# A change to a kernel

A Trainium2 kernel in raw Bass. Each change is traced through the code before it is run; then its result is given, and at the end why.

## The inputs

From the reference program:

~~~python
kernel_name = 'mk_flamingo_gated_d2_seqx_r8_3fdc34'
~~~

The reference program's inputs, by name, type and shape:

~~~text
x: float32 [4, 256, 256]
itok_BxS_13_99985: int32 [4, 256]
ctx_2048: float32 [4, 256, 256]
mask_BxSxS2_ff0: float32 [4, 256, 256]
g_xattn: float32 [2]
g_ffn: float32 [2]
L0_ffn_w_gate: float32 [1024, 256]
L0_ffn_w_up: float32 [1024, 256]
L0_ffn_w_down: float32 [256, 1024]
L1_xattn_wq: float32 [256, 256]
L1_xattn_bq: float32 [256]
L1_xattn_wk: float32 [256, 256]
L1_xattn_bk: float32 [256]
L1_xattn_wv: float32 [256, 256]
L1_xattn_bv: float32 [256]
L1_xattn_wo: float32 [256, 256]
L1_xattn_bo: float32 [256]
L1_ffn_positions: int32 [2, 128]
L1_ffn_ln1_w: float32 [256]
L1_ffn_ln2_w: float32 [256]
L1_ffn_q_w: float32 [3072, 256]
L1_ffn_kv_w: float32 [4160, 256]
L1_ffn_o_w: float32 [256, 2048]
L1_ffn_gate_w: float32 [16, 256]
L1_ffn_w1: float32 [16, 352, 256]
L1_ffn_w2: float32 [16, 256, 176]
L1_ffn_sh_gu_w: float32 [704, 256]
L1_ffn_sh_down_w: float32 [256, 352]
~~~

## The kernel

This version passes the check below. Parts that the changes do not touch are left out, as marked.

~~~python
import concourse.bass as bass
from concourse import mybir
from contextlib import ExitStack
P = 128
B, S, D = 4, 256, 256
T = B * S // P
TB = S // P
C = D // P
E0 = 4
VOCAB = 12500
F0 = 1024
FC = F0 // P
# ... lines 13 to 29 left out
def flamingo(nc, x, itok, ctxT, mask, gates, w_gate, w_up, w_down, wq, wkT, wvT, wo, bq, bk, bv, bo,
             ln1c, ln2c, qwT, kwT, vwT, owT, gate_wT, w_moe, ident_d, tri_d, sel_d, out):
# ... lines 32 to 34 left out
    with ctx:
# ... lines 36 to 42 left out
        armK = sb("armK", [P, 16384])
# ... lines 44 to 46 left out
        keysT = armK[:, 0:8192].bitcast(fp16).rearrange("p (b k j n) -> p b k j n", b=B, k=XH // 2, j=2)
        bkb = armK[:, 8192:8448]
        stage = armK[:, 9216:10240].bitcast(fp16).rearrange("p (w n) -> p w n", w=2)
        kstage, qstage = stage[:, 0, :], stage[:, 1, :]
        temps = armK[:, 10240:16384]
# ... lines 52 to 62 left out
        sel = armK[0:3 * E1, 14336:14336 + ROUTED * P // 2].bitcast(bf16)
        wTb = armK[0:3 * E1, 15744:15744 + T * P // 2].bitcast(bf16)
        xT2 = armK[:, 12288:14336].bitcast(fp16).rearrange("p (k c n) -> p k c n", k=2, c=C)
# ... lines 66 to 81 left out
        for n in range(PIECES):
            PLACES["k", n] = (armK, PIECE * n), (armK, PIECE * (n - 1) if n else 8192)
            PLACES["q", n] = (armK, 4096 + PIECE * n), (armK, 4096 + PIECE * (n - 1))
            PLACES["v", n] = (armR, 16896 + PIECE * n), (armR, 16896 + PIECE * (n - 1)) if n else (xw8, 0)
            PLACES["o", n] = ((armK, 9216 + PIECE * n) if n < 3 else (armR, 19968),
                              (armK, 9216 + PIECE * (n - 1) if n else 7168))
# ... lines 88 to 160 left out
        xwc = sb("xwc", [P, 4, 4])
        cc = sb("cc", [P, T, 8])
        mxC, nmC = sb("mxC", [P, 2, XH]), sb("nmC", [P, 2, XH])
        rdC = sb("rdC", [P, XH])
        mxD, nmD, rsD, riD = (sb(n, [P, 2, 2]) for n in ("mxD", "nmD", "rsD", "riD"))
        lg = sb("lg", [P, 2, 8, E1])
        lw = sb("lw", [P, 2, 3 * E1], bf16)
        wqo = hid[:, 0:4, :].rearrange("p (k c) n -> p k c n", k=2)
        diag = hid[:, 4:6, :].rearrange("p a (i n) -> p (a i) n", i=2)
        bank = [ctx.enter_context(nc.psum_tensor(f"bank{i}", [P, 512], f32)) for i in range(8)]
        def halfs(i):
            return bank[i][:, :].bitcast(bf16)
        names = ("x0 x1 tok gates ctx wkv consts raw biases wqo tri ln gw sel qw kw vw ow ow_last").split()
        ld = {n: sem("ld_" + n) for n in names}
        ld_mask = [sem(f"ld_mask{i}") for i in range(2)]
        ld_moe = [sem(f"ld_moe{i}") for i in range(len(LOADS))]
        st_out = sem("st_out")
        vec_step, pow_in, pow_out = sem("vec_step"), sem("pow_in"), sem("pow_out")
        (identb_ready, tg_ready, ones_ready, vaug_zero, kproj, keys_staged, keys_T, keysT_ready, stage_zero, keys_zero, vproj, v_ready, wabs_ready,
         wsum_ready, ternary_ready, xwb_ready, xwT_psum, xwT_ready, diag_ready, swb_psum, swb_ready) = (
            sem(n) for n in ("identb_ready tg_ready ones_ready vaug_zero kproj keys_staged keys_T keysT_ready stage_zero keys_zero vproj v_ready "
                             "wabs_ready wsum_ready ternary_ready xwb_ready xwT_psum xwT_ready diag_ready swb_psum "
                             "swb_ready").split())
        a_h, a_hTp, a_hTs, a_z, a_zsel, a_th, a_gu, a_guTp, a_guTs, a_y, a_x1 = (
            sem("a_" + n) for n in "h hTp hTs z zsel th gu guTp guTs y x1".split())
        b_xq, b_xqTp, b_xqTs, b_gu, b_th, b_p, b_q, b_qTp, b_qTs, b_d, b_x2 = (
            sem("b_" + n) for n in "xq xqTp xqTs gu th p q qTp qTs d x2".split())
        (c_xq, c_xqTp, c_xqTs, c_qp, c_q, c_qTp, c_qTs, c_s, c_sm, c_nm, c_p, c_pTp, c_pTs, c_pv, c_pvs, c_oT, c_o,
         c_oqTp, c_oqTs, c_op, c_x3) = (
            sem("c_" + n) for n in "xq xqTp xqTs qp q qTp qTs s sm nm p pTp pTs pv pvs oT o oqTp oqTs op x3".split())
        (d_h, d_xn, d_vo, d_vofree, d_qkp, d_qs, d_s, d_sm, d_nm, d_e, d_p, d_pTp, d_pTs, d_a, d_as) = (
            sem("d_" + n) for n in "h xn vo vofree qkp qs s sm nm e p pTp pTs a as".split())
        (e_x2, e_x2Tp, e_x2Ts, e_lg, e_lgs, e_ex, e_w, e_wTp, e_wTs, e_gu, e_wb, e_th, e_gud, e_act, e_dn, e_acc, e_yT,
         e_yt, e_out, e_prod, e_hi) = (
            sem("e_" + n) for n in "x2 x2Tp x2Ts lg lgs ex w wTp wTs gu wb th gud act dn acc yT yt out prod hi".split())
        w_hi, w_lo, d_xT2, d_qh, d_ah, trib_ready, d_op, d_added = (sem(n) for n in "w_hi w_lo d_xT2 d_qh d_ah trib_ready d_op d_added".split())
        b_cols, b_scaled, c_qf, c_qhi, c_biased, magic_ready = (sem(n) for n in "b_cols b_scaled c_qf c_qhi c_biased magic_ready".split())
        NV = TB * (NH * HD // 512)
        VO = {}
        def vo_step(i, late):
            b, h = divmod(i, NH)
            if late:
                at = {7: ("X", 0), 8: ("X", 1), 9: ("G", 0), 10: ("G", 1), 15: ("W", 1)}
                return [(at[h][0], b - 1, at[h][1])] if b >= 1 and h in at else []
            if i == 0:
                return [(kind, 0, u) for kind in "TV" for u in range(TB)]
            todo = [("V", c, u) for c in range(B) for u in range(NV) if i == NH * c + 2 * u - 2]
            if b + 1 < B and h in (11, 13):
                todo.append(("T", b + 1, (h - 11) // 2))
            if b >= 1 and h == 15:
                todo.append(("W", b - 1, 0))
            return todo
        def vo_plan():
            order = [key for i in range(STEPS) for late in (False, True) for key in vo_step(i, late)] + LATE
            for n, key in enumerate(order):
                VO[key] = n
            return order
        STEPS = B * NH + 5
        LATE_AT = {at + u: (kind, B - 1, u) for kind, at in (("X", 2), ("G", 4), ("W", 11)) for u in range(TB)}
        LATE = list(LATE_AT.values())
        LATE_END = max(LATE_AT) + 1
        VO_ORDER = vo_plan()
        VO_END = len(VO_ORDER)
        XT2 = {key[:2]: 1 + n for n, key in enumerate([key for key in VO_ORDER if key[0] in "TX"])}
        def weights_bank(n):
            return 4 + n % 2 if n > LATE_END else 4
        def vo_bank(key):
            return 5 if key in LATE else 6
        MISC = {}
        READER = {"Th": a_hTs, "Tg": a_guTs, "TxB": b_xqTs, "TqB": b_qTs, "Dn": b_x2, "TxC": c_xqTs, "qp": c_q,
                  "TqC": c_qTs, "To": c_o, "Toq": c_oqTs, "op": c_x3}
        def misc_plan():
            uses = [("Th", 0)]
            for i in range(FRONT):
                for kind, t in (("TxB", i - 1), ("TqB", i - 2), ("Tg", i), ("To", i - 5), ("Dn", i - 2), ("Toq", i - 5),
                                ("Th", i + 1), ("op", i - 5), ("TxC", i - 2), ("qp", i - 2), ("TqC", i - 2)):
                    if 0 <= t < T:
                        uses.append((kind, t))
            for n, use in enumerate(uses):
                MISC[use] = n
# ... lines 241 to 246 stand in the diff
                KV[i, k] = item
        def misc_bank(kind, t):
            return 2 + MISC[kind, t] % 2
        block = ctx.enter_context(nc.Block())
        @block.sync
        def _(sp):
            sp.dma_start(xs[:, 0:2, :], x[:, 0:2, :]).then_inc(ld["x0"], 16)
            sp.dma_start(ctxT_sb[:, :, :], ctxT).then_inc(ld["ctx"], 16)
            sp.dma_start(xw[:, 0, :, :], wkT).then_inc(ld["wkv"], 16)
            sp.dma_start(xw[:, 1, :, :], wvT).then_inc(ld["wkv"], 16)
            for k, w in enumerate((w_gate, w_up, w_down)):
                sp.dma_start(wraw[:, k, :], w).then_inc(ld["raw"], 16)
            sp.dma_start(xs[:, 2:T, :], x[:, 2:T, :]).then_inc(ld["x1"], 16)
            sp.dma_start(tri[:, :], tri_d).then_inc(ld["tri"], 16)
            for i in range(2):
                sp.dma_start(maskt[:, i, :], mask[i]).then_inc(ld_mask[i], 16)
# ... lines 263 to 270 stand in the diff
            sp.dma_start(armR[:, 16896:20992], vwT).then_inc(ld["vw"], 16)
            sp.wait_ge(c_x3, T)
            sp.dma_start(armK[:, 9216:12288], owT[:, 0:3 * PIECE]).then_inc(ld["ow"], 16)
            sp.dma_start(sel, sel_d).then_inc(ld["sel"], 16)
            for k, (lo, hi) in enumerate(LOADS):
                if k == 1:
                    sp.wait_ge(w_lo, SPLIT["v", PIECES - 1] + 1)
                    sp.dma_start(raw_piece("o", PIECES - 1), owT[:, 3 * PIECE:4 * PIECE]).then_inc(ld["ow_last"], 16)
                    sp.wait_ge(w_lo, SPLIT["o", PIECES - 1] + 1)
                    sp.wait_ge(d_vo, VO["V", B - 1, NV - 1] + 1)
                if k == 2:
                    sp.wait_ge(d_a, B * NH)
                sp.dma_start(armR[:, place[lo]:place[lo] + WCH * (hi - lo)],
                             w_moe[:, WCH * lo:WCH * hi]).then_inc(ld_moe[k], 16)
            for t in range(T):
                sp.wait_ge(e_out, t + 1)
                sp.dma_start(out[:, t, :], xs[:, t, :]).then_inc(st_out, 16)
            sp.wait_ge(st_out, 16 * T)
        @block.gpsimd
        def _(pool):
            nc.gpsimd.memset(magic[:, :], MAGIC).then_inc(magic_ready, 1)
            nc.gpsimd.memset(nhalf[:, :], -0.5).then_inc(ones_ready, 1)
            nc.gpsimd.memset(ones[:, :], 1.0).then_inc(ones_ready, 1)
            pool.wait_ge(ones_ready, 2)
            nc.gpsimd.memset(armK[:, 9216:10240], 0.0).then_inc(stage_zero, 1)
            for k in range(JOBS):
                pool.wait_ge(pow_in, k + 1)
                nc.gpsimd.tensor_tensor(rstd[:, k:k + 1], powin[:, k:k + 1], nhalf[:, :], ALU.pow).then_inc(pow_out, 1)
                if k in BIAS_AT:
                    t = BIAS_AT[k]
                    pool.wait_ge(swb_ready, 4)
                    pool.wait_ge(c_xq, t + 1)
                    nc.gpsimd.tensor_tensor(xs[:, t, :], xs[:, t, :], bob[:, :], ALU.add).then_inc(c_biased, 1)
                if k == 1:
                    nc.gpsimd.memset(vaug[:, :, :, :], 0.0).then_inc(vaug_zero, 1)
                    nc.gpsimd.memset(armK[:, 0:8192], 0.0).then_inc(keys_zero, 1)
                    pool.wait_ge(vaug_zero, 1)
                    for j in range(XG):
                        v = vaug.rearrange("p t (g j) a -> p t g j a", j=XG)[:, :, :, j, XG * XD + j:XG * XD + j + 1]
                        nc.gpsimd.memset(v, 1.0).then_inc(vaug_zero, 1)
        @block.vector
        def _(dve):
            steps = [0]
            def run(ins):
                steps[0] += 1
                ins.then_inc(vec_step, 1)
            def settle():
                dve.wait_ge(vec_step, steps[0])
            def step(ins):
                run(ins)
                settle()
            V = nc.vector
            def ln_stats(job, src, eps):
                job = JOB[job]
                step(V.bn_stats(st[:, :], src))
                step(V.bn_aggr(mv[:, job, :], st[:, :]))
                V.tensor_scalar(powin[:, job:job + 1], mv[:, job, 1:2], eps, None, ALU.add).then_inc(pow_in, 1)
            def ln_norm(job, src, dst):
                job = JOB[job]
                dve.wait_ge(pow_out, job + 1)
                return V.tensor_scalar(dst, src, mv[:, job, 0:1], rstd[:, job:job + 1], ALU.subtract, ALU.mult)
            dve.wait_ge(ld["consts"], 16)
            V.tensor_copy(identb[:, :], ident[:, :]).then_inc(identb_ready, 1)
            V.tensor_copy(identh[:, :], ident[:, :]).then_inc(identb_ready, 1)
            dve.wait_ge(ld["x0"], 16)
            ln_stats(("A", 0), xs[:, 0, :], 1e-5)
            ln_stats(("A", 1), xs[:, 1, :], 1e-5)
            dve.wait_ge(ld["tok"], 16)
            step(V.tensor_copy(tok[:, :], tok_i[:, :]))
            for e in range(1, E0):
                run(V.tensor_scalar(ge[:, e - 1, :], tok[:, :], float(e * (VOCAB // E0)), None, ALU.is_ge))
            settle()
            run(V.tensor_scalar(em[:, 0, :], ge[:, 0, :], -1.0, 1.0, ALU.mult, ALU.add))
            run(V.tensor_tensor(em[:, 1, :], ge[:, 0, :], ge[:, 1, :], ALU.subtract))
            run(V.tensor_tensor(em[:, 2, :], ge[:, 1, :], ge[:, 2, :], ALU.subtract))
            run(V.tensor_copy(em[:, 3, :], ge[:, 2, :]))
            settle()
            dve.wait_ge(tg_ready, 1)
            step(V.tensor_scalar(ey[:, :, :], em[:, :, :], tg[:, 0:1], 0.5, ALU.mult, ALU.mult))
            ln_norm(("A", 0), xs[:, 0, :], hbuf[:, 0, :]).then_inc(a_h, 1)
# ... lines 351 to 355 left out
            def keys(t):
                if t == 0:
                    dve.wait_ge(ld["biases"], 64)
# ... lines 359 to 364 left out
            def values(t):
                if t == 0:
                    dve.wait_ge(vaug_zero, 1 + XG)
                    dve.wait_ge(ld["biases"], 64)
# ... lines 369 to 374 left out
            def int8_weights():
                dve.wait_ge(ld["wqo"], 32)
# ... lines 377 to 484 left out
            def c_query(t):
                dve.wait_ge(c_qp, t + 1)
                dve.wait_ge(c_xq, t + 1)
                h = hbuf[:, 2, :]
                step(V.scalar_tensor_tensor(h, bank[misc_bank("qp", t)][:, 0:D], cc[:, t, 1:2],
                                            swb[:, 0:2, :].rearrange("p a n -> p (a n)"), ALU.mult, ALU.mult))
                V.tensor_tensor(h, h, bqb[:, :], ALU.add).then_inc(c_qf, 1)
            def c_query_lo(t):
                dve.wait_ge(c_qhi, t + 1)
                rows = hbuf[:, 2, :].rearrange("p (h d) -> p h d", d=XD)
                s = qstage.rearrange("p (h k d) -> p h k d", h=XH, d=XD)
                V.tensor_tensor(s[:, :, 2, :], rows, s[:, :, 0, :], ALU.subtract).then_inc(c_q, 1)
            def c_scores(t, k):
# ... lines 498 to 501 left out
                dve.wait_ge(c_s, T * t + k + 1)
# ... lines 503 to 547 left out
            def vo_read(key):
                kind, b, u = key
                n = VO[key]
                p = vo_bank(key)
                t = TB * b + u
                if kind != "W":
                    dve.wait_ge(d_vo, n + 1)
                if kind in "TX":
                    if n == 0:
                        dve.wait_ge(ld["ln"], 32)
                    w = ln1_sb if kind == "T" else ln2_sb
                    run(V.tensor_scalar(ctxT_sb[:, 0, P * t:P * t + P], bank[p][:, 0:P], w[:, 0:1], None, ALU.mult))
                    V.tensor_scalar(ctxT_sb[:, 1, P * t:P * t + P], bank[p][:, P:2 * P], w[:, 1:2], None,
                                    ALU.mult).then_inc(d_vofree, 1)
                    dve.wait_ge(d_vofree, n + 1)
                    full, hi, lo = (a[:, :, P * t:P * t + P] for a in (ctxT_sb, xT2[:, 0], xT2[:, 1]))
                    step(V.tensor_scalar(hi, full, XSCALE, None, ALU.mult))
                    V.scalar_tensor_tensor(lo, full, XSCALE, hi, ALU.mult, ALU.subtract).then_inc(d_xT2, 1)
                elif kind == "V":
                    q, l = divmod(u, TB)
                    V.tensor_scalar(vals[:, b % 2, l, 512 * q:512 * q + 512], bank[p][:, :], 1 / (XSCALE * WSCALE),
                                    None, ALU.mult).then_inc(d_vofree, 1)
                elif kind == "G":
                    L = lg[:, u, :, :]
                    step(V.tensor_reduce(L[:, 0, 8:9], bank[p][:, 0:E1], AX.X, ALU.max, negate=True))
                    V.tensor_scalar(L[:, 1, :], bank[p][:, 0:E1], L[:, 0, 8:9], None, ALU.add).then_inc(d_vofree, 1)
                else:
                    dve.wait_ge(e_w, t + 1)
                    dve.wait_ge(ld["sel"], 16)
                    dve.wait_ge(d_vo, n + 1)
                    V.tensor_copy(wTb[:, P * t:P * t + P], halfs(p)[0:3 * E1, 0:P]).then_inc(d_vofree, 1)
            def split_lo(kind, n):
                w = split_piece(kind, n)
                dve.wait_ge(w_hi, SPLIT[kind, n] + 1)
                V.scalar_tensor_tensor(w[:, 1, :], raw_piece(kind, n), WSCALE, w[:, 0, :], ALU.mult,
                                       ALU.subtract).then_inc(w_lo, 1)
            int8_weights()
            for i in range(FRONT):
                a, g, m, s, o = (0 <= i - n < T for n in (0, 1, 2, 3, 5))
                if a:
                    zsel(i)
                if s:
                    c_scores(i - 3, 0)
                if (i, 0) in KV:
                    (keys if KV[i, 0][0] == "K" else values)(KV[i, 0][1])
                if a:
                    a_gated(i)
                if g:
                    b_hidden(i - 1, 0)
                if s:
                    c_scores(i - 3, 1)
                if (i, 1) in KV:
                    (keys if KV[i, 1][0] == "K" else values)(KV[i, 1][1])
                if o:
                    c_out(i - 5)
                if i == FRONT - 1:
                    for u in range(TB):
                        vo_read(("T", 0, u))
                if m:
                    b_back(i - 2)
                    c_stats(i - 2)
                if s:
                    c_scores(i - 3, 2)
                if (i, 2) in KV:
                    (keys if KV[i, 2][0] == "K" else values)(KV[i, 2][1])
                if m:
                    c_front(i - 2)
                if i + 1 < T:
                    a_norm(i + 1)
                if i == 0:
                    ternary_scales()
                    ternary(0)
                    ternary(1)
                if a:
                    x1(i)
                    b_stats(i)
                if s:
                    c_scores(i - 3, 3)
                if (i, 3) in KV:
                    (keys if KV[i, 3][0] == "K" else values)(KV[i, 3][1])
                if o:
# ... lines 629 to 644 stand in the diff
                    (keys if KV[i, 5][0] == "K" else values)(KV[i, 5][1])
                if g:
                    b_quant(i - 1)
                if s:
                    c_scores(i - 3, 6)
                if g:
                    b_round(i - 1)
                if i == 0:
                    dve.wait_ge(ld["x1"], 16)
                if i == 1:
                    ternary(2)
                    int8_scales()
                if i + 2 < T:
# ... lines 658 to 666 stand in the diff
                            stage(u)
                if i == FRONT - 1:
                    split_lo("q", 0)
            def d_softmax(g):
                r = g % 2
                dve.wait_ge(d_s, g + 1)
                run(V.tensor_reduce(mxD[:, r, 0:1], bank[2 + r][:, 0:P], AX.X, ALU.max))
                step(V.tensor_reduce(mxD[:, r, 1:2], bank[2 + r][:, P:3 * P], AX.X, ALU.max))
                V.tensor_scalar(nmD[:, r, :], mxD[:, r, :], -SCALE / QSCALE ** 2, None, ALU.mult).then_inc(d_nm, 1)
            def d_normalise(g):
                r = g % 2
                dve.wait_ge(d_e, 2 * g + 2)
                step(V.reciprocal(riD[:, r, :], rsD[:, r, :]))
                run(V.tensor_scalar(probD[:, r, 0:P], probD[:, r, 0:P], riD[:, r, 0:1], None, ALU.mult))
                V.tensor_scalar(probD[:, r, P:3 * P], probD[:, r, P:3 * P], riD[:, r, 1:2], None,
                                ALU.mult).then_inc(d_p, 1)
            def d_qk_lo(g):
                dve.wait_ge(d_qh, g + 1)
                V.scalar_tensor_tensor(qk[:, g % 2, 1, :], bank[g % 2][:, :], QSCALE / (XSCALE * WSCALE),
                                       qk[:, g % 2, 0, :], ALU.mult, ALU.subtract).then_inc(d_qs, 1)
            def d_attn_lo(g):
                dve.wait_ge(d_ah, g + 1)
                V.scalar_tensor_tensor(attnT[:, g % 2, 1, :], bank[5][:, 0:S], QSCALE, attnT[:, g % 2, 0, :],
                                       ALU.mult, ALU.subtract).then_inc(d_as, 1)
            def d_add(b):
                dve.wait_ge(d_op, NH * (b + 1))
                for u in range(TB):
                    ins = V.scalar_tensor_tensor(hid[:, TB * b + u, :], bank[7][:, D * u:D * u + D],
                                                 1 / (QSCALE * WSCALE), hid[:, TB * b + u, :], ALU.mult, ALU.add)
                    run(ins) if u < TB - 1 else ins.then_inc(d_added, 1)
                dve.wait_ge(d_added, b + 1)
            def e_square(t):
                j = JOB["E", t]
                if t >= TB:
                    dve.wait_ge(d_vo, VO["X", t // TB - 1, t % TB] + 1)
                step(V.tensor_tensor_reduce(out=x2buf[:, t % TB, :], in0=hid[:, t, :], in1=hid[:, t, :], scale=1.0 / D,
                                            scalar=0.0, op0=ALU.mult, op1=ALU.add, accum_out=mv[:, j, 1:2]))
                V.tensor_scalar(powin[:, j:j + 1], mv[:, j, 1:2], 1e-6, None, ALU.add).then_inc(pow_in, 1)
            def e_scale(t):
                j = JOB["E", t]
                dve.wait_ge(pow_out, j + 1)
                V.tensor_scalar(x2buf[:, t % TB, :], hid[:, t, :], rstd[:, j:j + 1], None, ALU.mult).then_inc(e_x2, 1)
            def e_route(t):
                r = t % 2
                L = lg[:, r, :, :]
                mx8, pr, keep, w, r1, r2 = (L[:, i, :] for i in range(6))
                dve.wait_ge(e_ex, t + 1)
                step(V.tensor_reduce(mx8[:, 9:10], pr, AX.X, ALU.add))
                step(V.reciprocal(mx8[:, 10:11], mx8[:, 9:10]))
                step(V.tensor_scalar(pr, pr, mx8[:, 10:11], None, ALU.mult))
                step(V.max(mx8[:, 0:8], pr))
                step(V.memset(mx8[:, TOPK:8], 2.0))
                step(V.match_replace(out=keep, in_to_replace=mx8[:, 0:8], in_values=pr, imm_value=-1.0))
                step(V.tensor_scalar(keep, keep, 0.0, None, ALU.is_lt))
            def e_weights(t):
                r = t % 2
                L = lg[:, r, :, :]
                mx8, pr, keep, w, r1, r2 = (L[:, i, :] for i in range(6))
                step(V.tensor_tensor(w, keep, pr, ALU.mult))
                step(V.tensor_reduce(mx8[:, 9:10], w, AX.X, ALU.add))
                step(V.reciprocal(mx8[:, 10:11], mx8[:, 9:10]))
                step(V.tensor_scalar(w, w, mx8[:, 10:11], None, ALU.mult))
                if t >= 2:
                    dve.wait_ge(d_vo, VO["W", t // TB - 1, r] + 1)
                step(V.tensor_copy(lw[:, r, 0:E1], w))
                step(V.tensor_tensor(r1, w, lw[:, r, 0:E1], ALU.subtract))
                step(V.tensor_copy(lw[:, r, E1:2 * E1], r1))
                step(V.tensor_tensor(r2, r1, lw[:, r, E1:2 * E1], ALU.subtract))
                V.tensor_copy(lw[:, r, 2 * E1:3 * E1], r2).then_inc(e_w, 1)
            dve.wait_ge(ld["tri"], 16)
            V.tensor_copy(trib[:, :], tri[:, :]).then_inc(trib_ready, 1)
            G = B * NH
            for i in range(STEPS):
                b, h = divmod(i, NH)
                if 4 <= i < G + 4:
                    d_attn_lo(i - 4)
                if i == 0:
                    d_qk_lo(0)
                    split_lo("v", 0)
                    split_lo("v", 1)
# ... lines 747 to 757 left out
                if i in SPLIT_AT:
                    split_lo(*SPLIT_AT[i])
# ... lines 760 to 769 left out
            for n in range(2 * CH):
# ... lines 771 to 783 left out
                if EARLY <= n + AHEAD < CH:
                    split_lo("moe", n + AHEAD)
# ... lines 786 to 801 left out
        def _(act):
            A = nc.scalar
            for dst, src, n in ((ident[:, :], ident_d, "consts"),
# ... lines 805 to 809 left out
                act.dma_start(dst, src).then_inc(ld[n], 16)
            act.wait_ge(ld["gates"], 16)
# ... lines 812 to 863 left out
            def c_qT(t):
                act.wait_ge(c_qTp, t + 1)
                if t >= 2:
                    act.wait_ge(c_s, T * (t - 1))
                copy(qTC[:, t % 2, :, :], bank[misc_bank("TqC", t)][:, :].bitcast(fp16), c_qTs)
            def c_exp(t, g):
                act.wait_ge(c_nm, XG * t + g + 1)
                for h in range(XG * g, XG * g + XG):
                    sc = scores[:, t % 2, h, :]
                    ins = A.activation(sc, sc, ACT.Exp, bias=nmC[:, t % 2, h:h + 1])
                ins.then_inc(c_p, 1)
# ... lines 875 to 881 left out
                if t >= 1:
                    act.wait_ge(c_oT, t)
                copy(oT_sb[:, :, :], bank[6][0:XA, :], c_pvs)
            def c_oqT(t):
                act.wait_ge(c_oqTp, t + 1)
                if t >= 1:
                    act.wait_ge(c_op, t)
                copy(oqT[:, :, :], halfs(misc_bank("Toq", t))[:, 0:D], c_oqTs)
            def keys(t):
                act.wait_ge(keys_T, t + 1)
                b, l = divmod(t, TB)
                act.wait_ge(keys_zero, 1)
                for j in range(2):
                    rows = slice(64 * j, 64 * j + 64)
                    copy(keysT[rows, b, :, j, P * l:P * l + P],
                         bank[5][rows, :].bitcast(fp16).rearrange("p (k n) -> p k n", k=XH // 2), keysT_ready)
            def magnitudes():
                act.wait_ge(ld["raw"], 48)
                for k in range(3):
                    if k:
                        act.wait_ge(wabs_ready, k)
                    A.activation(armR[:, 6144:8192], wraw[:, k, :], ACT.Abs,
                                 accum_out=wsum[:, k:k + 1]).then_inc(wabs_ready, 1)
            def split_hi(kind, n):
                for k, (lo, hi) in enumerate(LOADS):
                    if (kind, n) == ("moe", lo):
                        act.wait_ge(ld_moe[k], 16)
                if kind in "kqv" and n == 0:
                    act.wait_ge(ld[kind + "w"], 16)
                if kind == "o":
                    act.wait_ge(ld["ow_last" if n == PIECES - 1 else "ow"], 16)
                if (kind, n) == ("k", 0):
                    act.wait_ge(keys_staged, T)
                if (kind, n) == ("v", 0):
                    act.wait_ge(c_op, T)
                if (kind, n) == ("moe", 0):
                    act.wait_ge(d_vo, VO["V", B - 1, TB - 1] + 1)
                if SPLIT[kind, n]:
                    act.wait_ge(w_lo, SPLIT[kind, n])
                A.activation(split_piece(kind, n)[:, 0, :], raw_piece(kind, n), ACT.Copy,
                             scale=WSCALE).then_inc(w_hi, 1)
            a_hT(0)
            for i in range(FRONT):
                a, g, m, s, r, o = (0 <= i - n < T for n in range(6))
                if g:
                    b_xT(i - 1)
                if a:
                    a_tanh(i)
                if i == 0:
                    magnitudes()
                if r:
                    c_pT(i - 4, 0)
                if g:
                    b_tanh(i - 1, 0)
                if KV.get((i, 0), "V")[0] == "K":
                    keys(KV[i, 0][1])
                if m:
                    b_qT(i - 2)
                if r:
                    c_pT(i - 4, 1)
                if a:
                    a_guT(i)
                if KV.get((i, 1), "V")[0] == "K":
                    keys(KV[i, 1][1])
                if r:
                    c_pT(i - 4, 2)
                if s:
                    c_exp(i - 3, 0)
                if o:
                    c_oqT(i - 5)
                if r:
                    c_pT(i - 4, 3)
                if i + 1 < T:
                    a_hT(i + 1)
                if KV.get((i, 2), "V")[0] == "K":
                    keys(KV[i, 2][1])
                if i == 1:
                    act.wait_ge(xwT_psum, 1)
                    copy(xwT.rearrange("p k c n -> p (k c n)"), halfs(4)[:, 0:1024], xwT_ready)
                if m:
# ... lines 962 to 973 stand in the diff
                    c_exp(i - 3, 2)
                if m:
                    c_qT(i - 2)
                if r:
                    c_pT(i - 4, 6)
                if g:
                    if i == 1:
                        act.wait_ge(magic_ready, 1)
                    b_scale(i - 1)
                if r:
                    c_pT(i - 4, 7)
# ... lines 985 to 993 stand in the diff
                for u in range(TB):
                    act.wait_ge(d_vofree, VO["G", b, u] + 1)
                    A.activation(lg[:, u, 1, :], lg[:, u, 1, :], ACT.Exp).then_inc(e_ex, 1)
            G = B * NH
            act.wait_ge(ternary_ready, 3)
            for i in range(STEPS):
                b, h = divmod(i, NH)
                if 4 <= i < G + 4:
                    g = i - 4
                    act.wait_ge(d_a, g + 1)
                    if g >= 2:
                        act.wait_ge(d_op, g - 1)
                    A.activation(attnT[:, g % 2, 0, :], bank[5][:, 0:S], ACT.Copy, scale=QSCALE).then_inc(d_ah, 1)
                if h == 11 and b >= 1:
                    route_exp(b - 1)
                if i < G:
                    act.wait_ge(d_qkp, i + 1)
                    if i >= 2:
                        act.wait_ge(d_s, i - 1)
                    A.activation(qk[:, i % 2, 0, :], bank[i % 2][:, :], ACT.Copy,
                                 scale=QSCALE / (XSCALE * WSCALE)).then_inc(d_qh, 1)
                if i == 0:
                    split_hi("v", 0)
                    split_hi("v", 1)
                if 2 <= i < G + 2:
                    g = i - 2
                    act.wait_ge(d_pTp, g + 1)
                    if g >= 2:
                        act.wait_ge(d_a, g - 1)
                    copy(probDT[:, g % 2, :], bank[4][:, 0:3 * P], d_pTs)
                if 1 <= i < G + 1:
                    g = i - 1
                    r = g % 2
                    act.wait_ge(d_nm, g + 1)
                    if g >= 2:
                        act.wait_ge(d_pTp, g - 1)
                    A.activation(probD[:, r, 0:P], bank[2 + r][:, 0:P], ACT.Exp, bias=nmD[:, r, 0:1],
                                 scale=SCALE / QSCALE ** 2, accum_out=rsD[:, r, 0:1]).then_inc(d_e, 1)
                    A.activation(probD[:, r, P:3 * P], bank[2 + r][:, P:3 * P], ACT.Exp, bias=nmD[:, r, 1:2],
                                 scale=SCALE / QSCALE ** 2, accum_out=rsD[:, r, 1:2]).then_inc(d_e, 1)
                if i in SPLIT_AT:
                    split_hi(*SPLIT_AT[i])
            for n in range(2 * CH):
                half, c = divmod(n, CH)
                r, rows = n % 2, P if c < CH - 1 else LAST
                act.wait_ge(e_gu, n + 1)
                if n >= 2:
                    act.wait_ge(e_act, n - 1)
                A.activation(thE[0:rows, r, :], bank[2 * r][0:rows, :], ACT.Tanh,
                             scale=0.5 / (WSCALE * XSCALE)).then_inc(e_th, 1)
                if EARLY <= n + AHEAD < CH:
                    split_hi("moe", n + AHEAD)
                if n == 6:
                    route_exp(B - 1)
                if c < ROUTED:
                    act.wait_ge(e_prod, half * ROUTED + c + 1)
                else:
                    act.wait_ge(e_gud, n + 1)
                if n >= 2:
                    act.wait_ge(e_dn, n - 1)
                copy(actE[0:rows, r, 0, :], thE[0:rows, r, :], e_hi)
                if c == CH - 1:
                    act.wait_ge(e_dn, n + 1)
                    for k in range(C):
                        copy(ctxT_sb[:, k, 512 * half:512 * half + 512], bank[6 + k][:, :], e_yT)
        @block.tensor
        def _(pe):
            M = nc.tensor.matmul
            Tr = nc.tensor.transpose
            def key_value(item):
                n = list(KV.values()).index(item)
                if n == 0:
                    pe.wait_ge(ld["wkv"], 32)
                else:
                    before, tile = list(KV.values())[n - 1]
                    if before == "K":
                        pe.wait_ge(keys_staged, tile + 1)
                    else:
                        pe.wait_ge(v_ready, XG * (tile + 1))
                kind, t = item
# ... lines 1074 to 1167 left out
            def c_score(t, k):
# ... lines 1169 to 1174 left out
                M(bank[SB[k % 2]][:, :], qTC[:, t % 2, k, :], keysT[:, t // TB, k, :, :],
                  start=True, stop=True).then_inc(c_s, 1)
# ... lines 1177 to 1213 left out
            def vo_make(key):
# ... lines 1215 to 1227 left out
                elif kind == "G":
                    pe.wait_ge(d_vofree, VO["X", b, u] + 1)
                    pe.wait_ge(ld["gw"], 16)
# ... lines 1231 to 1266 left out
            pe.wait_ge(ld["ctx"], 16)
            for i in range(FRONT):
# ... lines 1269 to 1310 left out
                if i == FRONT - 1:
# ... lines 1312 to 1340 left out
                if i == FRONT - 1:
# ... lines 1342 to 1420 left out
            for n in range(2 * CH):
# ... lines 1422 to 1427 left out
                if n == 0:
                    pe.wait_ge(ld["sel"], 16)
# ... lines 1430 to 1461 left out
def kernel(**inputs):
# ... lines 1463 to 1492 left out
    arrays = {
# ... lines 1494 to 1512 left out
        "kwT": pieces(kv[:NH * HD]),
# ... lines 1514 to 1529 left out
~~~

## The check

Each version is built for the chip and then run in the instruction-level simulator with its race detector on. The run must end, and the outputs must be finite and agree with the reference within bounds. A version can fail by a data race, a semaphore race, a deadlock, NaN or inf, wrong values, a read of memory that it has not written, or a refusal by the build. The simulator fills memory that was never written with NaN and refuses most reads of bytes that still belong to an earlier tile. The race detector takes semaphore waits and drains, with what follows from them, as order. Queue order serves between TensorE's matmuls and transposes, except in the row-tile case below; on another engine it does not order a compute instruction's write after an earlier compute instruction's read, whatever the distance. It also counts as data races, when nothing orders them, two engines on one PSUM bank and 32-partition quadrant, reads included; two matmuls from different row tiles of one tiling mode into one bank and quadrant; and two Pool instructions in which different Q7 cores both read or both write the same 16 partitions, the cores being counted from each operand's start partition. A wait on an engine's compute instruction covers its earlier compute instructions. Most reads of SBUF or PSUM bytes last written under another tensor's name are refused, padding included.

## Change 1, to the kernel above

~~~diff
--- before.py
+++ after.py
@@ -241,6 +241,7 @@
             return uses
         FRONT = T + 5
         MISC_USES = misc_plan()
+        KEY_SPLITS = range(FRONT - 6, FRONT - 2)
         KV = {}
         for i, tiles in ((1, range(0, 3)), (2, range(3, 6)), (3, range(6, 8))):
             for k, item in enumerate([("K", t) for t in tiles] + [("V", t) for t in tiles]):
@@ -263,8 +264,9 @@
             for t in range(2, T):
                 sp.wait_ge(c_sm, XH * (t - 1))
                 sp.dma_start(maskt[:, t % 2, :], mask[t]).then_inc(ld_mask[t % 2], 16)
-            sp.wait_ge(c_s, T * T // 2)
-            sp.dma_start(armK[:, 0:4096], kwT).then_inc(ld["kw"], 16)
+                if t == T // 2 + 1:
+                    sp.wait_ge(c_s, T * T // 2)
+                    sp.dma_start(armK[:, 0:4096], kwT).then_inc(ld["kw"], 16)
             sp.wait_ge(c_s, T * T)
             sp.dma_start(armK[:, 4096:8192], qwT).then_inc(ld["qw"], 16)
             sp.wait_ge(c_pv, XG * T)
@@ -629,16 +631,16 @@
                     c_back(i - 5)
                 if g:
                     b_hidden(i - 1, 1)
+                if m:
+                    c_query(i - 2)
                 if s:
                     c_scores(i - 3, 4)
                 if (i, 4) in KV:
                     (keys if KV[i, 4][0] == "K" else values)(KV[i, 4][1])
                 if m:
-                    c_query(i - 2)
+                    c_query_lo(i - 2)
                 if a:
                     b_front(i)
-                if m:
-                    c_query_lo(i - 2)
                 if s:
                     c_scores(i - 3, 5)
                 if (i, 5) in KV:
@@ -658,9 +660,8 @@
                     ln_stats(("A", i + 2), xs[:, i + 2, :], 1e-5)
                 if s:
                     c_scores(i - 3, 7)
-                if i in (FRONT - 4, FRONT - 3):
-                    split_lo("k", 2 * (i - FRONT + 4))
-                    split_lo("k", 2 * (i - FRONT + 4) + 1)
+                if i in KEY_SPLITS:
+                    split_lo("k", KEY_SPLITS.index(i))
                 if i == FRONT - 3:
                     for stage in (d_stats, d_square, d_scale):
                         for u in range(TB):
@@ -962,12 +963,12 @@
                     c_xT(i - 2)
                 if g:
                     b_tanh(i - 1, 1)
-                if s:
-                    c_exp(i - 3, 1)
                 if r:
                     c_pT(i - 4, 4)
                 if m:
                     c_query_hi(i - 2)
+                if s:
+                    c_exp(i - 3, 1)
                 if r:
                     c_pT(i - 4, 5)
                 if s:
@@ -985,9 +986,8 @@
                     c_oT_(i - 4)
                 if s:
                     c_exp(i - 3, 3)
-                if i in (FRONT - 4, FRONT - 3):
-                    split_hi("k", 2 * (i - FRONT + 4))
-                    split_hi("k", 2 * (i - FRONT + 4) + 1)
+                if i in KEY_SPLITS:
+                    split_hi("k", KEY_SPLITS.index(i))
                 if i == FRONT - 1:
                     split_hi("q", 0)
             def route_exp(b):
~~~

### Trace

1. The hunks in order.
 - New `KEY_SPLITS = range(FRONT - 6, FRONT - 2)`. T = 8 and FRONT = 13, so this is 7, 8, 9, 10.
 - SP: the `kwT` load into armK[0:4096] moves from after the mask loop into it, at t = 5, with its wait on c_s.
 - Vector: `c_query` goes ahead of `c_scores(i - 3, 4)` and slot (i, 4) of KV; `c_query_lo` goes ahead of `b_front`. They touch hbuf[:, 2], qstage, a misc PSUM bank, c_qf and c_q.
 - Vector: one `split_lo("k", n)` per trip, i = 7..10, instead of two at i = 9 and two at 10.
 - Scalar: `c_exp(i - 3, 1)` goes behind `c_pT(i - 4, 4)` and `c_query_hi`.
 - Scalar: `split_hi("k", n)` on the same four trips.

2. The index arithmetic. `KEY_SPLITS.index(i)` gives 0, 1, 2, 3 at i = 7, 8, 9, 10. Before, i = 9 gave pieces 0 and 1, and i = 10 gave 2 and 3. The same four pieces are issued in the same order on both engines, so w_hi and w_lo still count in SPLIT order. `FRONT` is defined just above the new line, and both engine bodies are closures that see the name.

3. Can SP now block the masks? At t = 5 SP first passes `sp.wait_ge(c_sm, XH * (t - 1))`. keysT holds 8192 fp32 columns, or 16384 fp16, as 4 × XH/2 × 2 × 256 (one score is 512 wide), so XH = 16 and the wait is c_sm >= 64: tiles 0 to 3 softmasked. Vector's `c_scores` waits `c_s >= T * t + k + 1`, so its last part of tile 3 needed c_s >= 32. The added wait is c_s >= T*T//2 = 32, already met there. Masks 6 and 7 are merely issued after one more DMA; nothing is held.

4. Does the kw load overwrite keys still in use? armK[0:4096] is b = 0 and 1 of keysT, since each b takes 2048 columns. `c_score` reads `keysT[:, t // TB, ...]`, so b = 0, 1 serve tiles 0 to 3, and c_s >= 32 means those 32 matmuls completed. Tiles 4 to 7 read columns 4096 to 8191. The threshold and the destination are unchanged, and the wait directly precedes the DMA on its own queue. That closes on `sp.wait_ge(c_s, T * T // 2)`.

5. Piece 0 at i = 7. `split_hi` waits `ld["kw"]` at 16, then `keys_staged` at T. Key tiles are in KV at i = 1..3 only (K0-K2, K3-K5, K6-K7), so the second is met long before. The destination is armK from 8192, one PIECE. From the places, pieces 0 to 3 step through 0:4096, so PIECE = 1024 and the destination is 8192:9216. It covers bkb (8192:8448), read last by keys(7); keys_staged at 8 orders that. stage begins at 9216, so kstage and qstage, the latter still used until i = 9 by c_query_hi and c_query_lo, are clear of it by exactly zero columns.
 Could another live view stand in 8448:9216, for instance bqb, read by c_query through tile 7 at i = 9? The printed views of armK name none there. Lines 44 to 46 and 52 to 62 are left out and are not guessed at.

6. Pieces 1 to 3. Piece 1 goes to armK 0:1024, the raw bytes of piece 0. `act.wait_ge(w_lo, SPLIT[kind, n])` is w_lo >= 1, so split_lo of piece 0 finished reading. Piece 3 writes 2048:3072 after w_lo >= 3. None goes beyond 4096, where tiles 4 to 7 are still scored at i = 7..10. split_lo waits `w_hi >= SPLIT + 1`, which follows Scalar's ld wait, so its read of raw follows the DMA too.

7. Does a split at i = 7 deadlock Vector and Scalar? Vector at the end of trip 7 waits w_hi >= 1, which Scalar gives at the end of its trip 7. Scalar comes there after `c_exp(4, 3)`, needing c_nm from the last score parts of tile 4; Vector's `c_scores(i - 3, 7)` stands just before split_lo. Scalar's printed trip-7 work on a_tanh(7), b_scale(6) and b_tanh(6, 1) is fed by Vector calls of the same trip, which all precede the split. The kw load behind it needs c_sm of tile 3, finished on trip 6. At i = 8 Scalar needs w_lo >= 1, from trip 7. No circle appears.

8. hbuf[:, 2] across trips. `c_query` writes it, and on the previous trip c_query_hi (Scalar) and c_query_lo (Vector) read it. Scalar's read is ordered by `dve.wait_ge(c_qhi, t + 1)` in c_query_lo. Vector's own earlier read needs a wait, as queue order does not put a write after a read; later settled steps on the Vector queue, such as b_stats's through `ln_stats`-style `step` calls or the `step(V.bn_stats...)` calls, cover it while they exist. For trips past the last `ln_stats(("A", i + 2))` (i = 5), b_stats is left out in body.

9. Correction to step 8: a closer wait is available. PE's TqC(t) must follow c_q, Scalar's `c_qT(t)` waits c_qTp, and PE's scores of tile t need qTC; Vector's c_scores of tile t waits c_s. On trip i + 1, c_scores(i - 2, 0..3) is that very tile t = i - 2, and it precedes the new position of c_query(i - 1). Thus c_s >= 8t + 1 already follows c_q of tile t. The write in c_query is ordered on every trip, moved or not.

10. Between c_query and c_query_lo. Now c_scores(., 4) and KV (i, 4) stand there. With m true, (i, 4) exists only at i = 2: items K3, K4, K5, V3, V4, V5, so it is values(4). At i = 3 there are four items. Do values or c_scores write hbuf[:, 2] or qstage? Their bodies are partly left out (369 to 374, 498 to 501 and from 503 on). v_ready counts XG per tile, which fits XG writes into vaug per tile; no printed line shows hbuf there.

11. Operands of c_query. `dve.wait_ge(c_xq, t + 1)` and `c_qp >= t + 1` stand inside it and move with it. The second instruction reads h after `step`. The PSUM bank of "qp" has `READER["qp"]` = c_q, incremented by c_query_lo, later than the bank read. qstage slot 2 is written after c_qhi as before.

12. Is c_qp reachable earlier? Vector now waits c_qp before c_scores(., 4). PE's qp must not stand behind a matmul needing that part. Scores alternate between two banks (`SB[k % 2]`), so score 6 needs part 4 read, while scores 4 and 5 need parts 2 and 3, already done. At i = 2, V5 on PE needs V4 evacuated, by `v_ready`. A hang would need qp to follow score 6, or V5, on PE. Lines 1269 to 1340 are left out, so the position is not settled. For its inputs, on trips 2 to 8: c_xT(i - 2) precedes b_tanh(i - 1, 1) on Scalar, which feeds b_hidden(i - 1, 1) just before c_query, so the transposed input is ready.

13. Scalar's swap. c_query_hi waits c_qf from c_query, which needs no c_exp(i - 3, 1). Delaying c_exp(., 1) delays c_p of tile i - 3; c_pT on this trip is for tile i - 4, whose exps were all issued on the previous trip. c_exp keeps its own `c_nm` wait. No circle.

14. Weighing. Race, values and counts close on printed lines. What remains open is the unseen PE place of qp and the unprinted views of armK near 8448:9216; neither shows a fault. The riskiest new access is piece 0 at i = 7 into 8192:9216, closed by `act.wait_ge(keys_staged, T)` and by stage starting at 9216. The forecast is a pass, with a deadlock at c_query the main alternative.

Verdict before the run: it passes the check (chance of passing: 72 in 100).

### Result

The version passed the check.

## Why change 1 passed

A near version deadlocked:

~~~text
DeadlockException: Deadlock detected!
simulate(): machine quiescent with 8 timeline(s) still parked — deadlock:
  Core 0: DVE waits for ACT, ACT waits for SP, SP waits for DVE.
  Core 0: DVE is stuck at I-1381 (TensorScalarPtr, kernel.py:583): w_hi (Sem229) is 0 and must be >= 1. ACT I-4286 (Activation, kernel.py:921) would add 1, but comes 1 instruction after I-4285, where ACT is stuck; 40 more instructions would add to it.
  Core 0: ACT is stuck at I-4285 (EventSemaphore, just before kernel.py:921): ld_kw (Sem115) is 0 and must be >= 16. SP I-76 (DMACopy, kernel.py:268) would add 16, but comes 1 instruction after I-74, where SP is stuck.
[cut]
~~~

From that version to this one:

~~~diff
--- before.py
+++ after.py
@@ -265,6 +265,7 @@
                 sp.wait_ge(c_sm, XH * (t - 1))
                 sp.dma_start(maskt[:, t % 2, :], mask[t]).then_inc(ld_mask[t % 2], 16)
-            sp.wait_ge(c_s, T * T // 2)
-            sp.dma_start(armK[:, 0:4096], kwT).then_inc(ld["kw"], 16)
+                if t == T // 2 + 1:
+                    sp.wait_ge(c_s, T * T // 2)
+                    sp.dma_start(armK[:, 0:4096], kwT).then_inc(ld["kw"], 16)
             sp.wait_ge(c_s, T * T)
             sp.dma_start(armK[:, 4096:8192], qwT).then_inc(ld["qw"], 16)
~~~

The place most easily broken is the earlier first key split. On trip i = 7 Vector issues `split_lo("k", 0)` behind `c_scores(4, 7)`, so it has by then softmasked tiles 0 to 4, which is c_sm = 16 × 5 = 80. It then blocks for w_hi >= 1; Scalar's `split_hi` blocks for ld_kw >= 16; and only SP's `kwT` DMA gives that.

In the near version this DMA stands behind the whole mask loop. The last trip, t = 7, waits `c_sm >= XH * (t - 1)` = 96, which needs tile 5, scored on Vector's trip 8, behind the split. That is the circle in the message: DVE on `w_hi`, ACT on `ld_kw`, SP on DVE. The cut message does not name SP's semaphore. It is likely c_sm at t = 7, since c_s is raised by PE.

Here the load is issued at t = 5. It follows c_sm >= 64 (tile 3, trip 6) and c_s >= 32, both met before trip 7, and it still follows the last read of keys 0 to 3. The earlier kernel split at i = 9, after tile 5 was masked on trip 8, so the late load was harmless there.

The rule is from the message, where ACT and SP are each stuck just ahead of the instruction that is needed: each queue stops at its first unmet wait.

The trace in hindsight. The forecast was right. Step 7 decided it: "The kw load behind it needs c_sm of tile 3, finished on trip 6", with step 3's 64 and 32; both recount correctly. It did not show that the old place would need 96 against 80.

Step 14's "Race, values and counts close on printed lines" claims too much.

Steps 5 and 10 rest partly on left-out bodies. Step 9 assumes PE's wait on c_q, which is not printed, and step 12 leaves PE's order open. The pass settles step 12's fear of a hang and shows no conflict in 8448:9216 in the simulator; it settles neither for a chip (not run).

To carry over. When a consumer of a DMA moves to an earlier loop trip, compute every wait ahead of that DMA on its issuing queue, including those for unrelated loads, and compare the values with what the consumer's engine has already signalled.
